# A change to a kernel

A Trainium2 kernel in raw Bass. Each change is traced through the code before it is run; then its result is given, and at the end why.

## The inputs

From the reference program:

~~~python
kernel_name = 'mk_decoder_preln_d2_seqx_r4_1b1cef'
~~~

The reference program's inputs, by name, type and shape:

~~~text
x: float32 [4, 512, 512]
ctx_1024: float32 [4, 512, 256]
L0_attn_Wq: float32 [512, 256]
L0_attn_Wk: float32 [512, 256]
L0_attn_Wkg1: float32 [512, 16]
L0_attn_Wkg2: float32 [16, 256]
L0_attn_bkg2: float32 [256]
L0_attn_Wv: float32 [512, 512]
L0_attn_Wg: float32 [512, 512]
L0_attn_bg: float32 [512]
L0_attn_Wo: float32 [512, 512]
L0_attn_ln1_w: float32 [512]
L0_attn_ln2_w: float32 [512]
L0_attn_W1: float32 [512, 1408]
L0_attn_W3: float32 [512, 1408]
L0_attn_W2: float32 [1408, 512]
L0_xattn_Wq: float32 [128, 256]
L0_xattn_bq: float32 [128]
L0_xattn_Wk: float32 [128, 256]
L0_xattn_bk: float32 [128]
L0_ffn_Wr: float32 [32, 512]
L0_ffn_U: float32 [32, 512, 16]
L0_ffn_V: float32 [32, 16, 512]
L0_ffn_attr: float32 [32, 32]
L0_ffn_Wa: float32 [1, 32]
L1_attn_Wq: float32 [512, 2048]
L1_attn_Wk: float32 [512, 2048]
L1_attn_Wv: float32 [512, 2048]
L1_attn_conv_q_w: float32 [2048, 4]
L1_attn_conv_k_w: float32 [2048, 4]
L1_attn_conv_v_w: float32 [2048, 4]
L1_attn_A_log: float32 [1, 1, 16, 1]
L1_attn_Wfa: float32 [512, 128]
L1_attn_Wfb: float32 [128, 2048]
L1_attn_dt_bias: float32 [2048]
L1_attn_Wb: float32 [512, 16]
L1_attn_Wga: float32 [512, 128]
L1_attn_Wgb: float32 [128, 2048]
L1_attn_o_norm_w: float32 [128]
L1_attn_Wo: float32 [2048, 512]
L1_xattn_Wq: float32 [512, 512]
L1_xattn_bq: float32 [512]
L1_xattn_Wk: float32 [256, 512]
L1_xattn_bk: float32 [512]
L1_xattn_Wv: float32 [256, 512]
L1_xattn_bv: float32 [512]
L1_xattn_Wkv_dca: float32 [256, 1024]
L1_xattn_bkv_dca: float32 [1024]
L1_xattn_qn_w: float32 [32]
L1_xattn_qn_b: float32 [32]
L1_xattn_kn_w: float32 [32]
L1_xattn_kn_b: float32 [32]
L1_xattn_kn_dca_w: float32 [32]
L1_xattn_kn_dca_b: float32 [32]
L1_xattn_Wo: float32 [512, 512]
L1_xattn_bo: float32 [512]
L1_ffn_gate_w: float32 [512, 8]
L1_ffn_w1: float32 [8, 512, 448]
L1_ffn_w2: float32 [8, 448, 512]
L1_ffn_w3: float32 [8, 512, 448]
L1_ffn_sw1: float32 [512, 448]
L1_ffn_sw2: float32 [448, 512]
L1_ffn_sw3: float32 [512, 448]
L1_ffn_expert_bias: float32 [8]
~~~

## The kernel

This version passes the check below. Parts that the changes do not touch are left out, as marked.

~~~python
import math
from contextlib import ExitStack
import concourse.bass as bass
from concourse import mybir
ALU = mybir.AluOpType
ACT = mybir.ActivationFunctionType
AX_X = mybir.AxisListType.X
F32 = mybir.dt.float32
U32 = mybir.dt.uint32
P = 128
B, L, D = 4, 512, 512
TJ = L // P
KD = D // P
NT = B * TJ
# ... lines 15 to 19 left out
        self.of = dict(zip(keys or names, self.sems))
# ... lines 21 to 24 left out
        run = [nums[0], nums[0]]
# ... lines 26 to 36 left out
def rsqrt_small(act, S, src, dst, ready, done):
    act.wait_ge(S[ready], 1)
    act.activation(dst, src, ACT.Ln)
    act.drain()
    act.activation(dst, dst, ACT.Exp, scale=-0.5)
    act.drain().then_inc(S[done], 1)
def layernorm_T(nc, C, S, b, xT, w=None):
    x, xn, ps = C.x, C.xn, C.ps
    with nc.Block() as blk:
        @blk.vector
        def _(dve):
# ... lines 48 to 54 left out
            dve.drain().then_inc(S["ln_var"], 1)
            dve.wait_ge(S["ln_rstd"], 1)
            for j in range(TJ):
                dve.tensor_scalar(xn[:, j, :], x[:, TJ * b + j, :], C.mv[:, j, 0:1], C.rstd[:, j:j + 1],
                                  ALU.subtract, ALU.mult).then_inc(S["ln_xn"], 1)
        @blk.scalar
        def _(act):
            rsqrt_small(act, S, C.var[:, :], C.rstd[:, :], "ln_var", "ln_rstd")
            if w is None:
                for k in range(KD):
                    act.wait_ge(S["ln_tr"], k + 1)
                    act.copy(xT[:, k, :], ps[:, k, :])
        @blk.tensor
        def _(pe):
            if w is None:
                pe.wait_ge(S["ln_xn"], TJ)
                for k in range(KD):
                    for j in range(TJ):
                        mm = pe.transpose(ps[:, k, P * j:P * j + P], xn[:, j, P * k:P * k + P], C.ident[:, :])
                    mm.then_inc(S["ln_tr"], 1)
    if w is not None:
        rmsnorm_T(nc, C, S, xn, xT, w, "r1")
def rmsnorm_T(nc, C, S, src, xT, w, tag):
    ps = C.ps
    with nc.Block() as blk:
        @blk.scalar
        def _(act):
# ... lines 82 to 84 left out
            act.activation(C.var[:, :], C.ss[:, :], ACT.Ln, scale=1.0 / D, bias=C.eps5[:, 0:1])
            act.drain()
            act.activation(C.rstd[:, :], C.var[:, :], ACT.Exp, scale=-0.5).then_inc(S[tag + "_rstd"], 1)
            for k in range(KD):
                act.wait_ge(S[tag + "_tr"], k + 1)
                act.activation(xT[:, k, :], ps[:, k, :], ACT.Copy, scale=w[:, k:k + 1])
        @blk.vector
        def _(dve):
            dve.wait_ge(S[tag + "_rstd"], 1)
            for j in range(TJ):
                dve.tensor_scalar(C.xr[:, j, :], src[:, j, :], C.rstd[:, j:j + 1], None,
# ... lines 96 to 106 left out
LN_SIGNALS = ["ln_var", "ln_rstd", "ln_xn", "ln_tr"]
# ... lines 108 to 131 left out
def gla_layer(nc, C, W):
    H, KH, VH, F = 16, 16, 32, 1408
    FM = F // P
    x, ps, ident = C.x, C.ps, C.ident
    with ExitStack() as ctx:
        def sb(name, shape, dt=F32):
            return ctx.enter_context(nc.sbuf_tensor("g_" + name, shape, dt))
        S = Signals(nc, ctx, ["g_ld"])
# ... lines 140 to 145 left out
        C.xn = xa
        C.xr = sb("xr", [P, TJ, D])
# ... lines 148 to 154 left out
        with ctx2:
# ... lines 156 to 180 left out
            mom = sa("mom", [P, 2, TJ * H])
# ... lines 182 to 208 left out
            with nc.Fori(0, B) as b:
# ... lines 210 to 243 left out
                for t0 in range(0, KD, 2):
# ... lines 245 to 247 left out
                    with nc.Block() as blk:
# ... lines 249 to 323 left out
                        def _(act):
                            for u in range(2):
                                act.wait_ge(St_[u]["gp"], 1)
                                act.activation(dec2[:, u, :], ps[:, 4 * u, :], ACT.Abs, bias=bkg[:, t0 + u:t0 + u + 1])
                                act.drain().then_inc(St_[u]["abs"], 1)
                                act.activation(dec2[:, u, :], dec2[:, u, :], ACT.Exp, scale=-1.0)
                            act.drain()
                            for u in range(2):
                                act.activation(dec2[:, u, :], dec2[:, u, :], ACT.Ln, bias=1.0
                                               ).then_inc(St_[u]["softplus"], 1)
                            for u in range(2):
# ... lines 335 to 338 left out
                                act.mul(kS[:, u, :], ps[:, 4 * u + 2, :], float(VH) ** -0.5).then_inc(s["qk_sb"], 1)
                            for u in range(2):
                                act.wait_ge(St_[u]["summed"], 1)
                                act.activation(dec[:, u, :], dec[:, u, :], ACT.Exp, scale=-1.0 / 16.0
# ... lines 343 to 439 left out
                with nc.Block() as blk:
                    ov = o[:, :, :].rearrange("p j (h d) -> p (j h) d", d=VH)
                    rv = C.xr[:, :, :].rearrange("p j (h d) -> p (j h) d", d=VH)
                    def each(m):
                        return mom[:, m, :].unsqueeze(2).broadcast_to((P, TJ * H, VH))
                    @blk.vector
                    def _(dve):
                        dve.tensor_reduce(mom[:, 0, :], ov, AX_X, ALU.add)
                        dve.drain()
                        dve.tensor_scalar(mom[:, 0, :], mom[:, 0, :], 1.0 / VH, None, ALU.mult)
# ... lines 450 to 454 left out
                        dve.tensor_reduce(mom[:, 1, :], rv, AX_X, ALU.add)
# ... lines 456 to 466 left out
                    def _(act):
                        act.wait_ge(Sn["n_sq"], 1)
                        act.activation(mom[:, 1, :], mom[:, 1, :], ACT.Ln, scale=1.0 / VH, bias=C.eps5[:, 0:1])
                        act.drain()
                        act.activation(mom[:, 1, :], mom[:, 1, :], ACT.Exp, scale=-0.5)
# ... lines 472 to 542 left out
def context_mix(nc, C, W):
    CK = 2
    x, ps, ident = C.x, C.ps, C.ident
    with ExitStack() as ctx:
        def sb(name, shape, dt=F32):
            return ctx.enter_context(nc.sbuf_tensor("m_" + name, shape, dt))
        S = Signals(nc, ctx, ["m_ld"])
        Sb = Signals(nc, ctx, LN_SIGNALS + ["m_ctx", "m_qk", "m_qkc", "m_e", "m_max", "m_exp", "m_p", "m_at", "m_atc",
                                            "m_yy"])
        C.xn = sb("xn", [P, TJ, D])
# ... lines 553 to 567 left out
        with nc.Fori(0, B) as b:
            Sb.fresh()
            layernorm_T(nc, C, Sb, b, xT)
            with nc.Block() as blk:
# ... lines 572 to 598 left out
                def _(act):
                    act.wait_ge(Sb["m_qk"], 1)
                    act.activation(qT[:, :], ps[:, 4, :], ACT.Identity, bias=bq[:, 0:1]).then_inc(Sb["m_qkc"], 1)
                    act.wait_ge(Sb["m_qk"], 2)
                    act.activation(kT[:, :], ps[:, 5, :], ACT.Identity, bias=bk[:, 0:1]).then_inc(Sb["m_qkc"], 1)
                    for m in range(TJ):
                        act.wait_ge(Sb["m_max"], m + 1)
                        act.activation(att[:, m, :], ps[:, m, :], ACT.Exp, bias=mx[:, m:m + 1],
# ... lines 607 to 638 left out
def low_rank_ffn(nc, C, W):
    NS, R, AD = 32, 16, 32
    x, ps, ident = C.x, C.ps, C.ident
    with ExitStack() as ctx:
        def sb(name, shape, dt=F32):
            return ctx.enter_context(nc.sbuf_tensor("f_" + name, shape, dt))
        S = Signals(nc, ctx, ["f_ld", "f_aw"])
        Sb = Signals(nc, ctx, LN_SIGNALS + ["f_sc", "f_scc", "f_max", "f_exp", "f_hu", "f_hg", "f_tr", "f_trc", "f_y"])
        C.xn = sb("xn", [P, TJ, D])
# ... lines 648 to 685 left out
        with nc.Fori(0, B) as b:
            Sb.fresh()
            layernorm_T(nc, C, Sb, b, xT)
            with nc.Block() as blk:
# ... lines 690 to 713 left out
                def _(act):
# ... lines 715 to 718 left out
                    for j in range(TJ):
                        act.activation(e[:, j, :], sc[:, j, :], ACT.Exp, bias=nmx[:, j:j + 1], accum_out=sm[:, j:j + 1])
# ... lines 721 to 762 left out
def delta_attention(nc, C, W):
    LAST = len(LEVELS) - 1
    H, NCH = 16, NT
    TOK = B * L
    x, ps, ident = C.x, C.ps, C.ident
    with ExitStack() as ctx:
        def sb(name, shape, dt=F32):
            return ctx.enter_context(nc.sbuf_tensor("d_" + name, shape, dt))
        S = Signals(nc, ctx, ["d_ld", "d_scr"] + LN_SIGNALS)
# ... lines 772 to 781 left out
        beta_t = sb("beta_t", [P, NCH, H])
        negA = sb("negA", [P, H])
        dtb = sb("dtb", [P, H])
        cw = sb("cw", [P, 3, H, 4])
# ... lines 786 to 794 left out
        with ExitStack() as pre:
# ... lines 796 to 799 left out
            wb = pre.enter_context(nc.sbuf_tensor("d_wb", [P, KD, H], F32))
            betaT = pre.enter_context(nc.sbuf_tensor("d_betaT", [H, TOK], F32))
# ... lines 802 to 804 left out
            with nc.Fori(0, B) as b:
                S.fresh()
                layernorm_T(nc, C, S, b, xTb)
                with nc.Block() as blk:
                    @blk.tensor
                    def _(pe):
                        for n, (w, m) in enumerate(((wfa, P), (wga, P), (wb, H))):
# ... lines 812 to 814 left out
                        for j in range(TJ):
                            for k in range(KD):
                                mm = pe.matmul(ps[:, 3, H * j:H * j + H], xTb[:, k, P * j:P * j + P], wb[:, k, :],
                                               start=(k == 0), stop=(k == KD - 1))
                        mm.then_inc(S["ln_tr"], 1)
                    @blk.scalar
                    def _(act):
                        act.wait_ge(S["ln_tr"], KD + 1)
                        act.copy(f1T[:, bass.ds(L * b, L)], ps[:, 0, :])
                        act.copy(g1T[:, bass.ds(L * b, L)], ps[:, 1, :])
                        act.activation(betaT[:, bass.ds(L * b, L)], ps[0:H, 2, :], ACT.Sigmoid)
                        act.activation(beta_t[:, bass.ds(TJ * b, TJ), :],
                                       ps[:, 3, 0:TJ * H].rearrange("p (j h) -> p j h", h=H), ACT.Sigmoid)
# ... lines 828 to 832 left out
            with nc.Block() as blk:
                @blk.sync
                def _(sp):
                    sp.dma_start(C.scratch[0:H, :], betaT[:, :]).then_inc(S["d_scr"], 16)
                    sp.wait_ge(S["d_scr"], 16)
                @blk.scalar
                def _(act):
                    act.activation(negA[:, :], negA[:, :], ACT.Exp)
                    act.drain().then_inc(S["ln_var"], 1)
                @blk.vector
                def _(dve):
                    dve.wait_ge(S["ln_var"], 1)
# ... lines 845 to 875 left out
        with nc.Block() as blk:
            @blk.sync
            def _(sp):
                load_head(sp, H - 1, S["d_ld"])
# ... lines 880 to 883 left out
        with nc.Fori(0, H) as h:
            Sp.fresh()
            with nc.Block() as blk:
# ... lines 887 to 960 left out
                def _(act):
# ... lines 962 to 976 left out
                    for b in range(B):
                        act.wait_ge(Sp["p_gate"], b + 1)
                        act.activation(seq(dec, b), ps[:, 4 + b, :], ACT.Abs, bias=dtb[:, bass.ds(h, 1)]
                                       ).then_inc(Sp["p_abs"], 1)
                    act.drain()
                    act.activation(dec[:, :], dec[:, :], ACT.Exp, scale=-1.0)
                    copy_raw(0)
                    act.drain()
                    for b in range(B):
                        act.activation(seq(dec, b), seq(dec, b), ACT.Ln, bias=1.0).then_inc(Sp["p_sp"], 1)
                    copy_raw(1)
                    for b in range(B):
                        act.wait_ge(Sp["p_sum"], b + 1)
                        act.activation(seq(dec, b), seq(dec, b), ACT.Exp, scale=negA[:, bass.ds(h, 1)]
                                       ).then_inc(Sp["p_dec"], 1)
                    silu(0)
                    for u in range(2, LU):
                        copy_raw(u)
                        silu(u - 1)
                        if B <= u < 2 * B:
                            b = u - B
                            act.wait_ge(Sp["p_go"], b + 1)
                            act.activation(sg[:, L * b:L * b + L], ps[:, 3, :], ACT.Tanh, scale=0.5
                                           ).then_inc(Sp["p_th"], 1)
                        if u == 2 * B:
                            for b in range(B):
                                act.wait_ge(Sp["p_ss"], b + 1)
                                act.activation(seq(Y_, b), ps[:, 4 + b, :], ACT.Ln, bias=C.eps6[:, 0:1]
                                               ).then_inc(Sp["p_ln"], 1)
                            act.drain()
                            for b in range(B):
                                act.activation(seq(Y_, b), seq(Y_, b), ACT.Exp, scale=-0.5
# ... lines 1009 to 1013 left out
                    for b in range(B):
                        act.wait_ge(Sp["p_vt"], b + 1)
                        for c in range(TJ):
                            a = P * (TJ * b + c)
                            act.activation(vb[:, a:a + P], ps[:, b, P * c:P * c + P], ACT.Copy,
                                           scale=beta_t[:, TJ * b + c, bass.ds(h, 1)])
# ... lines 1020 to 1072 left out
            with nc.Block() as blk:
# ... lines 1074 to 1166 left out
                def _(dve):
                    def mask(l, w):
                        for b in range(B):
                            cs = slice(TJ * b, TJ * b + TJ)
# ... lines 1171 to 1174 left out
                            dve.tensor_tensor(second(M_[:, cs, :], w), packed(bank[:, :, 0, :], w),
                                              packed(maskf[:, l, :].unsqueeze(1).broadcast_to((P, TJ, 64)), w),
                                              ALU.mult)
                            dve.copy_predicated(second(A_[:, cs, :], w),
# ... lines 1179 to 1183 left out
                    for b in range(B):
                        cs = slice(TJ * b, TJ * b + TJ)
                        dve.tensor_tensor(N_[:, cs, :], eye, M_[:, cs, :], ALU.subtract)
                        dve.wait_ge(Sl["l_y"], b + 1)
                        dve.tensor_tensor(T_[:, cs, :], eye, ps[:, 4 + b, :].rearrange("p (c s) -> p c s", c=TJ),
# ... lines 1189 to 1191 left out
                    for l in range(1, LAST + 1):
# ... lines 1193 to 1196 left out
                        for b in range(B):
                            cs = slice(TJ * b, TJ * b + TJ)
# ... lines 1199 to 1203 left out
                            elif l < LAST:
                                for n in blocks(w):
                                    two = slice(n + w, n + 2 * w)
                                    op = dve.tensor_scalar(T_[two, cs, n:n + w], bank[two, :, n:n + w], -1.0, None,
                                                           ALU.mult)
                            else:
                                op = dve.tensor_scalar(N_[0:w, cs, w:], bank[0:w, :, w:], -1.0, None, ALU.mult)
# ... lines 1211 to 1213 left out
                def _(act):
                    act.activation(fac[:, 2, :], sumq[:, :], ACT.Ln, bias=C.eps6[:, 0:1])
                    act.drain()
                    act.activation(fac[:, 0, :], fac[:, 2, :], ACT.Exp, scale=-0.5, bias=C.lnsd[:, 0:1])
                    for l in range(1, LAST + 1):
                        w = LEVELS[l]
                        for b in range(B):
                            cs = slice(TJ * b, TJ * b + TJ)
                            bank = ps[:, 4 + b, :].rearrange("p (c s) -> p c s", c=TJ)
                            act.wait_ge(Sl["l_y"], B * l + b + 1)
                            if w < 32:
                                op = act.activation(halves(of(Y_, b), w)[0], halves(ps[:, 4 + b, :], w)[0], ACT.Copy,
                                                    scale=rowm[:, l:l + 1])
                            else:
                                for n in blocks(w):
                                    two = slice(n + w, n + 2 * w)
                                    op = act.copy(Y_[two, cs, n:n + w], bank[two, :, n:n + w])
# ... lines 1231 to 1263 left out
            with nc.Block() as blk:
# ... lines 1265 to 1349 left out
                def _(act):
                    for c in range(TJ):
                        for b in range(B):
                            act.wait_ge(Sr["r_u"], B * c + b + 1)
                            if c >= 1:
                                act.wait_ge(Sr["r_o"], B * (c - 1) + b + 1)
                                act.wait_ge(Sr["r_st"], B * (c - 1) + b + 1)
                            act.copy(U_(b), ps[:, b, P:2 * P]).then_inc(Sr["r_uc"], 1)
                        for b in range(B):
                            act.wait_ge(Sr["r_o"], B * c + b + 1)
                            act.copy(Y_[:, TJ * b + c, :], ps[:, 4 + b, 0:P]).then_inc(Sr["r_oc"], 1)
                        act.drain()
                        for b in range(B):
                            cc = TJ * b + c
                            act.activation(A_[:, cc, :], Y_[:, cc, :], ACT.Square, accum_out=fac[:, 1, cc:cc + 1])
                    act.drain().then_inc(Sr["r_ms"], 1)
                    act.wait_ge(Sr["r_var"], 1)
                    act.activation(fac[:, 2, :], fac[:, 1, :], ACT.Ln, scale=1.0 / P, bias=C.eps6[:, 0:1])
# ... lines 1368 to 1374 stand in the diff
    dve.drain()
# ... lines 1376 to 1388 stand in the diff
        dve.tensor_scalar(xn(j), C.x[:, j, :], C.mva[:, j, 0:1], C.rstda[:, j:j + 1],
                          ALU.subtract, ALU.mult).then_inc(S["ln_xn"], 1)
def cross_attention(nc, C, W):
    H, HD, CK, NM, G4 = 16, 32, 2, L - 16, 4
    NG = NT * G4
    x, ps, ident = C.x, C.ps, C.ident
    PROLOGUE = [("T", 0), ("V", 0), ("V", 1), ("K", 0), ("K", 1), ("K", 2), ("K", 3), ("Q", 0), ("V", 2), ("V", 3),
                ("KT", 0), ("KT", 1), ("KT", 2), ("KT", 3), ("QT", 0)]
    def slots(G):
        t, s = divmod(G, G4)
        a, z = [(("T", t + 1), ("K", t + TJ)), (("Q", t + 1), None), (("KT", t + TJ), ("Y", t - 1)),
                (("QT", t + 1), ("V", t + TJ))][s]
        real = lambda i: i if i is not None and 0 <= i[1] < NT else None
        return real(a), real(z)
    STEPS = NG + 3
    ORDER = PROLOGUE + [i for G in range(STEPS) for i in slots(G) if i is not None]
    MADE = {i: n + 1 for n, i in enumerate(ORDER)}
    BANK = {i: n % 8 if n < len(PROLOGUE) else 7 for n, i in enumerate(ORDER)}
    OF_ACT = ("T", "KT", "QT")
    TAKEN = {}
    for i in ORDER:
        mine = i[0] in OF_ACT
        TAKEN[i] = 1 + sum((o[0] in OF_ACT) == mine for o in TAKEN)
    BEFORE, last = {}, {}
    for i in ORDER:
        BEFORE[i] = last.get(BANK[i])
        last[BANK[i]] = i
    FIRST = [("K", 0), ("K", 1), ("K", 2), ("K", 3), ("Q", 0)]
    NORM = {i: n for n, i in enumerate(i for i in ORDER if i[0] in ("K", "Q"))}
    def taken(i):
        return "w_act" if i[0] in OF_ACT else "w_dve"
    with ExitStack() as ctx:
        def sb(name, shape, dt=F32):
# ... lines 1422 to 1428 stand in the diff
        xT = sb("xT", [P, 2, KD, P])
        wq = sb("wq", [P, KD, D])
        wkv = sb("wkv", [P, CK, 2 * D])
        wdc = sb("wdc", [P, CK, 2 * D])
        wo = sb("wo", [P, KD, D])
        bq = sb("bq", [P, D])
        bkv = sb("bkv", [P, 2 * D])
        bdc = sb("bdc", [P, 2 * D])
        bk3 = sb("bk3", [P, 2, D])
        bo = sb("bo", [P, D])
        nw = sb("nw", [P, 6])
        isd = sb("isd", [P, 2])
        hm = sb("hm", [P, 6, 64])
        cT = sb("cT", [P, 2, CK, 3 * P])
        c3 = sb("c3", [P, 2, 2, CK, P])
        raw = sb("raw", [P, 6, D])
        sq = sb("sq", [P, 2, D])
        mom = sb("mom", [P, 2, H])
# ... lines 1447 to 1463 left out
        def raw_of(i):
            return raw[:, i[1] % TJ if i[0][0] == "K" else TJ + i[1] % 2, :]
        def heads(ap):
            return ap.rearrange("p (h d) -> p h d", d=HD)
        kh = lambda ap: ap.rearrange("p (h e) -> p h e", e=2 * HD)[:, :, 0:HD]
        vh = lambda ap: ap.rearrange("p (h e) -> p h e", e=2 * HD)[:, :, HD:]
        S.fresh()
        with nc.Block() as blk:
            @blk.sync
            def _(sp):
                def context(b):
                    src = W["ctx_1024"].rearrange("b (k p) n -> b p k n", p=P)[b]
                    if b >= 2:
                        sp.wait_ge(S["w_made"], MADE[("V", TJ * (b - 2) + TJ - 1)])
# ... lines 1478 to 1492 left out
            def _(pe):
                def item(i):
# ... lines 1495 to 1499 left out
                    if kind == "T":
                        pe.wait_ge(S["ln_xn"], t + 1)
                        for k in range(KD):
                            mm = pe.transpose(bank[:, P * k:P * k + P], xn_of(t)[:, P * k:P * k + P], ident[:, :])
                    elif kind == "Q":
                        if t == 0:
                            pe.wait_ge(S["x_cen"], 3)
                        pe.wait_ge(S["w_act"], TAKEN[("T", t)])
                        for k in range(KD):
                            mm = pe.matmul(bank, xT[:, t % 2, k, :], wq[:, k, :], start=(k == 0), stop=(k == KD - 1))
                    elif kind in ("K", "V"):
                        if t == 0:
                            pe.wait_ge(S["x_w0"], 32)
                            if kind == "K":
                                pe.wait_ge(S["x_cen"], 1)
                        if t == TJ - 1:
                            pe.wait_ge(S["x_w1"], 32)
                            if kind == "K":
# ... lines 1518 to 1520 left out
                        cols = kh if kind == "K" else vh
                        own = slice(0, D) if kind == "K" else slice(D, 2 * D)
# ... lines 1523 to 1530 left out
                    elif kind in ("KT", "QT"):
                        pe.wait_ge(S["x_nrm"], NORM[(kind[0], t)] + 1)
# ... lines 1533 to 1540 left out
                    mm.then_inc(S["w_made"], 1)
                def scores(G):
                    t, g = divmod(G, G4)
                    b = t // TJ
                    if g == 0:
                        pe.wait_ge(S["w_act"], TAKEN[("QT", t)])
                        if t % TJ == 0:
                            pe.wait_ge(S["w_act"], TAKEN[("KT", t + TJ - 1)])
                    if G == 0:
                        pe.wait_ge(S["w_dve"], TAKEN[("V", TJ - 1)])
                    else:
                        pe.wait_ge(S["x_exp"], G4 * G)
                    for u in range(G4):
                        r = slice(HD * u, HD * u + HD)
                        mm = pe.matmul(ps[:, u, :], qT[r, t % 2, g, :], kT[r, b % 2, g, :], start=True, stop=True)
                    mm.then_inc(S["x_s"], 1)
                def mix(G):
# ... lines 1558 to 1564 left out
                    if g == 0 and t % TJ == 0:
                        pe.wait_ge(S["w_dve"], TAKEN[("V", t + TJ - 1)])
                    pe.transpose(ps[:, 6, P:2 * P], rs[:, G % 2, :], ident[:, :])
                    for n in range(TJ):
                        for u in range(G4):
                            h = G4 * g + u
                            mm = pe.matmul(ps[HD * u:HD * u + HD, 6, 0:P], v[:, b % 2, n, HD * h:HD * h + HD],
# ... lines 1572 to 1592 left out
                    if 2 <= G < NG + 2:
                        mix(G - 2)
                    if one is not None:
                        item(one)
                    if 1 <= G <= NG:
                        turn(G - 1, 2)
                        turn(G - 1, 3)
                    if two is not None:
                        item(two)
            @blk.scalar
            def _(act):
                def evict(i):
                    kind, t = i
                    b, j = divmod(t, TJ)
                    bank = ps[:, BANK[i], :]
                    act.wait_ge(S["w_made"], MADE[i])
# ... lines 1609 to 1623 stand in the diff
                            op = act.activation(kT[:, b % 2, :, NM:L], kv[:, :, n:P], ACT.Identity,
                                                scale=nw[:, 4:5], bias=nw[:, 5:6])
                    op.then_inc(S["w_act"], 1)
                def square(i):
                    m = NORM[i]
                    act.wait_ge(S["w_dve"], TAKEN[i])
# ... lines 1630 to 1641 stand in the diff
                        if G >= 2:
                            act.wait_ge(S["x_pt"], G4 * (G - 2) + u + 1)
                        act.activation(pr[:, G % 2, u, 0:NM], ps[:, u, 0:NM], ACT.Exp, bias=nm[:, G % 2, u:u + 1],
                                       accum_out=sm[:, G % 2, u:u + 1]).then_inc(S["x_exp"], 1)
                def turned(G, u):
                    if 0 <= G < NG:
                        act.wait_ge(S["x_pt"], G4 * G + u + 1)
                        if G >= 2:
                            act.wait_ge(S["x_mix"], G - 1)
                        act.copy(pT[:, G % 2, u, :], ps[:, 4, :]).then_inc(S["x_pta"], 1)
                act.dma_start(isd[:, :], W["c_isd"]).then_inc(S["x_w2"], 16)
                act.dma_start(bkv[:, 0:D], everywhere(W["L1_xattn_bk"])).then_inc(S["x_w2"], 16)
                act.dma_start(bkv[:, D:2 * D], everywhere(W["L1_xattn_bv"])).then_inc(S["x_w2"], 16)
                act.dma_start(bq[:, :], everywhere(W["L1_xattn_bq"])).then_inc(S["x_w2"], 16)
                act.dma_start(bdc[:, 0:2 * D], everywhere(W["L1_xattn_bkv_dca"])).then_inc(S["x_w2"], 16)
                act.dma_start(wq[:, :, :], rows(W["L1_xattn_Wq"])).then_inc(S["x_w1"], 16)
# ... lines 1658 to 1668 stand in the diff
                for G in range(STEPS):
                    one, two = slots(G)
                    t, g = divmod(G, G4)
                    for u in range(G4):
                        exps(G, u)
                    if G < NG:
                        act.wait_ge(S["x_ed"], G + 1)
                        act.activation(ed[:, G % 2, :, :], ed[:, G % 2, :, :], ACT.Exp).then_inc(S["x_ede"], 1)
                    turned(G - 1, 0)
                    if one is not None and one[0] in OF_ACT:
                        evict(one)
# ... lines 1680 to 1691 stand in the diff
                    dve.tensor_reduce(hm[:, m, 0:n], ap, AX_X, ALU.add)
                    dve.drain()
                    dve.scalar_tensor_tensor(ap, hm[:, m, 0:n].unsqueeze(2).broadcast_to((P, n, HD)), -1.0 / HD, ap,
                                             ALU.mult, ALU.add)
                def evict(i):
                    kind, t = i
                    b, j = divmod(t, TJ)
                    bank = ps[:, BANK[i], :]
                    dve.wait_ge(S["w_made"], MADE[i])
                    if kind == "Y":
                        dve.wait_ge(S["x_bo"], t + 1)
                        op = dve.tensor_tensor(x[:, t, :], x[:, t, :], bank, ALU.add)
                    elif kind == "Q":
                        op = dve.tensor_tensor(raw_of(i), bank, bq[:, :], ALU.add)
                    elif kind == "K":
                        if t >= TJ:
                            dve.wait_ge(S["w_made"], MADE[("KT", t - TJ)])
                        bias = kh(bkv[:, :]) if j < TJ - 1 else heads(bk3[:, 0, :])
                        op = dve.tensor_tensor(heads(raw_of(i)), heads(bank), bias, ALU.add)
                    else:
                        bias = vh(bkv[:, :]) if j < TJ - 1 else heads(bk3[:, 1, :])
                        op = dve.tensor_tensor(heads(v[:, b % 2, j, :]), heads(bank), bias, ALU.add)
                    op.then_inc(S["w_dve"], 1)
                def squares(i):
                    m = NORM[i]
                    dve.wait_ge(S["x_sq"], m + 1)
                    if m >= 2:
                        dve.wait_ge(S["x_nrm"], m - 1)
                    dve.tensor_reduce(mom[:, m % 2, :], heads(sq[:, m % 2, :]), AX_X, ALU.add).then_inc(S["x_red"], 1)
                def dca_scale(G):
# ... lines 1722 to 1727 left out
                    dve.tensor_copy(heads(rs[:, s, :]), rsm[:, s, :].unsqueeze(2).broadcast_to((P, G4, HD)))
                    dve.drain()
                    dve.tensor_tensor(ratio[:, s, :], smd[:, s, :], sm[:, s, :], ALU.mult).then_inc(S["x_ratio"], 1)
                def maxima(G):
                    s = G % 2
                    dve.wait_ge(S["x_s"], G + 1)
# ... lines 1734 to 1736 left out
                    for u in range(G4):
                        dve.tensor_reduce(nm[:, s, u:u + 1], ps[:, u, 0:NM], AX_X, ALU.max, negate=True
                                          ).then_inc(S["x_max"], 1)
                    dve.drain()
                    dve.tensor_reduce(nmd[:, s, :], sd[:, s, :, :], AX_X, ALU.max, negate=True).then_inc(S["x_nmd"], 1)
                def mixed(G):
                    t, g = divmod(G, G4)
                    dve.wait_ge(S["x_mix"], G + 1)
                    if g == 0 and t >= 2:
                        dve.wait_ge(S["w_made"], MADE[("Y", t - 2)])
# ... lines 1747 to 1754 left out
                    dve.tensor_copy(pT[:, G % 2, u, :], ps[:, 5, :]).then_inc(S["x_ptd"], 1)
                dve.memset(c3[:, :, :, :, :], 0.0)
                dve.drain().then_inc(S["x_zero"], 1)
                ln_stats(dve, C, S, 0)
                ln_norm(dve, C, S, 0, xn_of)
                dve.wait_ge(S["x_w0"], 32)
                for k in range(CK):
                    centre(k, kh(wkv[:, k, :]), H)
                dve.drain().then_inc(S["x_cen"], 1)
                dve.wait_ge(S["x_w2"], 16 * 29)
                centre(2, kh(bkv[:, :]), H)
                centre(3, heads(bq[:, :]), H)
                centre(4, heads(bdc[:, 0:D]), H)
                dve.drain()
                for n, part in ((0, kh(bkv[:, :])), (1, vh(bkv[:, :]))):
                    own = slice(D * n, D * n + D)
# ... lines 1771 to 1777 stand in the diff
                dve.drain().then_inc(S["x_cen"], 1)
                centre(5, wq[:, :, :].rearrange("p k (h d) -> p (k h) d", d=HD), 4 * H)
                dve.drain().then_inc(S["x_cen"], 1)
                for i in (("V", 0), ("V", 1), ("K", 0), ("K", 1)):
                    evict(i)
                squares(("K", 0))
                evict(("K", 2))
                squares(("K", 1))
                evict(("K", 3))
                squares(("K", 2))
                evict(("Q", 0))
                squares(("K", 3))
                squares(("Q", 0))
                evict(("V", 2))
                evict(("V", 3))
                for G in range(STEPS):
# ... lines 1794 to 1809 left out
                    if g == 1 and ("K", t + TJ) in NORM:
                        squares(("K", t + TJ))
                    if g == 2 and ("Q", t + 1) in NORM:
                        squares(("Q", t + 1))
                    if t // TJ + 1 < B:
                        if t % TJ == 1 and g == 3:
                            ln_stats(dve, C, S, t // TJ + 1)
                        if t % TJ == 2 and g == 1:
                            dve.wait_ge(S["w_made"], MADE[("T", t + 1)])
                            ln_norm(dve, C, S, t // TJ + 1, xn_of)
            @blk.gpsimd
            def _(pool):
                def square(i):
                    kind, t = i
                    m = NORM[i]
                    src = raw_of(i)
                    pool.wait_ge(S["w_dve"], TAKEN[i])
                    if m >= 2:
                        pool.wait_ge(S["x_red"], m - 1)
                    pool.tensor_tensor(sq[:, m % 2, :], src, src, ALU.mult).then_inc(S["x_sq"], 1)
                def scale(i):
# ... lines 1831 to 1839 stand in the diff
                for G in range(STEPS):
                    t, g = divmod(G, G4)
                    if G < NG:
                        s = G % 2
                        pool.wait_ge(S["x_nmd"], G + 1)
                        if G >= 2:
                            pool.wait_ge(S["x_pr"], G - 1)
                        pool.tensor_tensor(ed[:, s, :, :], sd[:, s, :, :],
                                           nmd[:, s, :].unsqueeze(2).broadcast_to((P, G4, 16)), ALU.add
                                           ).then_inc(S["x_ed"], 1)
                        pool.wait_ge(S["x_ratio"], G + 1)
                        pool.tensor_tensor(pr[:, s, :, NM:L], ed[:, s, :, :],
                                           ratio[:, s, :].unsqueeze(2).broadcast_to((P, G4, 16)), ALU.mult
                                           ).then_inc(S["x_pr"], 1)
                    if g == 0 and t < NT:
                        pool.wait_ge(S["ln_xn"], t + 1)
                        pool.tensor_tensor(x[:, t, :], x[:, t, :], bo[:, :], ALU.add).then_inc(S["x_bo"], 1)
                    if g == 0 and ("K", t + TJ) in NORM:
                        square(("K", t + TJ))
                    if g == 1 and ("Q", t + 1) in NORM:
                        square(("Q", t + 1))
                    if g == 1 and ("K", t + TJ) in NORM:
# ... lines 1862 to 1867 stand in the diff
    TS = 256
    NR = 2 * TOK // TS + E - 1
    NS = TOK // TS
    FIRST = 5
    TILES = [(s, None) for s in range(FIRST)] + [(None, i) for i in range(NR)] + [(s, None) for s in range(FIRST, NS)]
    LAST = len(TILES) - 1
    MISC = [i for b in range(B) for i in [("T", b, k) for k in range(KD)] + [("G", b)]] + [("R", b) for b in range(B)] + ["C"]
    MADE = {i: n + 1 for n, i in enumerate(MISC)}
    BANK = {i: 6 + n % 2 for n, i in enumerate(MISC)}
    SORTED = MISC.index(("R", 0))
    SLOTS = 8
    x, ps, ident = C.x, C.ps, C.ident
    with ExitStack() as ctx:
        def sb(name, shape, dt=F32):
            return ctx.enter_context(nc.sbuf_tensor("e_" + name, shape, dt))
        S = Signals(nc, ctx, ["ln_var", "ln_rstd", "ln_xn", "e_ld", "e_sw", "m_made", "m_act", "m_dve", "e_max", "e_exp",
# ... lines 1884 to 1934 left out
        with nc.Block() as blk:
# ... lines 1936 to 1991 left out
            def _(pe):
# ... lines 1993 to 1998 left out
                def normed(b):
                    for k in range(KD):
                        bank = ready(("T", b, k))
                        if k == 0:
                            pe.wait_ge(S["ln_xn"], TJ * b + TJ)
# ... lines 2004 to 2094 left out
            def _(act):
# ... lines 2096 to 2103 left out
                def exps(b):
                    act.wait_ge(S["e_max"], b + 1)
                    for j in range(TJ * b, TJ * b + TJ):
                        act.activation(e[:, j, :], sc[:, j, :], ACT.Exp, bias=nmx[:, j:j + 1], accum_out=sm[:, j:j + 1])
# ... lines 2108 to 2111 left out
                        act.wait_ge(S["e_te"], 1)
                    ex = act.value_load(teu[0:1, i:i + 1], min_val=0, max_val=E - 1)
                    if i >= 2:
                        act.wait_ge(Se["ex_h"], 2 * FM * (FIRST + i - 1))
                    act.dma_start(w3[slot][:, :, :], W["L1_ffn_w3"][bass.ds(ex, 1)].rearrange("a (k p) n -> p (a k) n", p=P)
                                  ).then_inc(Se[f"ex_w13_{slot}"], 16)
                def turned(i):
                    for h in range(2):
                        act.wait_ge(Se["ex_tr"], 2 * i + h + 1)
                        if i >= 2 and h == 0:
                            act.wait_ge(Se["ex_h"], 2 * FM * (FIRST + i - 1))
                        act.copy(xs[:, i % 2, 2 * h:2 * h + 2, :].rearrange("p k t -> p (k t)"), ps[:, 6 + h, :]
                                 ).then_inc(Se["ex_xt"], 1)
                def silus(n):
                    for c in range(FM * n, FM * n + FM):
                        act.wait_ge(Se["ex_h"], 2 * c + 1)
# ... lines 2128 to 2145 stand in the diff
                exps(2)
                silus(1)
                exps(3)
                for n in range(2, LAST + 1):
                    silus(n)
                    if n == 2:
                        gate_weights(0)
                        gate_weights(1)
                    if TILES[n][1] is not None and TILES[n][1] + 2 < NR:
                        gate_weights(TILES[n][1] + 2)
                    if n < LAST and TILES[n + 1][1] is not None:
                        turned(TILES[n + 1][1])
            @blk.vector
            def _(dve):
                def choose(b):
                    cs = slice(TJ * b, TJ * b + TJ)
                    dve.wait_ge(S["m_act"], evicted(("G", b))[1])
                    dve.tensor_reduce(nmx[:, cs], sc[:, cs, :], AX_X, ALU.max, negate=True)
                    dve.drain().then_inc(S["e_max"], 1)
                    dve.wait_ge(S["e_exp"], b + 1)
                    dve.reciprocal(sm[:, cs], sm[:, cs])
                    dve.drain()
                    dve.tensor_tensor(e[:, cs, :], e[:, cs, :], sm[:, cs].unsqueeze(2).broadcast_to((P, TJ, E)), ALU.mult)
                    dve.drain()
                    dve.tensor_tensor(bi[:, cs, :], e[:, cs, :], eb[:, :].unsqueeze(1).broadcast_to((P, TJ, E)), ALU.add)
# ... lines 2171 to 2177 left out
                    dve.tensor_copy(idxf[:, cs, :], idx[:, :, 0:2])
                    dve.drain()
                    for r in range(2):
                        dve.tensor_tensor(oh[:, cs, r, :], iota[:, 0:E].unsqueeze(1).broadcast_to((P, TJ, E)),
                                          idxf[:, cs, r:r + 1].broadcast_to((P, TJ, E)), ALU.is_equal)
                    dve.drain()
                    dve.tensor_tensor(sel[:, cs, :], oh[:, cs, 0, :], oh[:, cs, 1, :], ALU.add)
                    for r in range(2):
                        dve.tensor_tensor(prod[:, :, r, :], oh[:, cs, r, :], e[:, cs, :], ALU.mult)
# ... lines 2187 to 2190 left out
                    dve.tensor_reduce(s2[:, cs, :], prod[:, :, :, :], AX_X, ALU.add)
# ... lines 2192 to 2197 left out
                def tiles_of():
                    dve.wait_ge(S["m_made"], MADE["C"])
                    dve.tensor_copy(cnt[:, :], ps[:, BANK["C"], 0:E]).then_inc(S["m_dve"], 1)
# ... lines 2201 to 2209 left out
                    dve.scalar_tensor_tensor(pos[:, :, :], tb[:, :].unsqueeze(1).broadcast_to((P, NT, E)), float(TS),
# ... lines 2211 to 2279 left out
                dve.tensor_scalar(thr[:, :], iota[:, 0:E], float(TS), None, ALU.mult)
# ... lines 2281 to 2294 left out
                ranked(2)
                ranked(3)
                tiles_of()
                for n in range(2, LAST + 1):
                    for m in range(FM):
                        gated(n, m)
                        if n in (2, 3):
                            scored(FM * (n - 2) + m)
                    added(n - 1)
                    if n == LAST:
                        dve.drain()
                        for t in range(NT - 4):
                            gathered(t)
                added(LAST)
                dve.drain()
                for t in range(NT - 4, NT):
# ... lines 2311 to 2316 stand in the diff
                    pool.wait_ge(S["e_row"], n + 1)
                    pool.indirect_dma_start(
                        C.rows_in, bass.IndirectOffsetOnAxis(ap=posu[:, r, j:j + 1], axis=0),
                        xn[:, j, :] if r else rows_[:, j % 4, :], None
                        ).then_inc(S["e_sctx" if r else f"e_sct{j % 4}"], 16)
                for slot in range(2):
                    pool.wait_ge(Se[f"ex_yst_{slot}"], 16 * ((NR - slot + 1) // 2))
                for t in range(NT):
                    for r in range(2):
                        q = 2 * t + r
                        if q >= NT:
                            pool.wait_ge(Se["ex_add"], (q - NT) // 2 + 1)
                        pool.indirect_dma_start(
                            xn[:, q % NT, :], None, C.rows_out,
                            bass.IndirectOffsetOnAxis(ap=posu[:, r, t:t + 1], axis=0)).then_inc(Se[f"ex_ga{q % NT}"], 16)
def program(nc, W, out, scratch, stages):
    with ExitStack() as ctx:
        C = Chip()
        sb = lambda name, shape: ctx.enter_context(nc.sbuf_tensor(name, shape, F32))
        C.x = sb("x", [P, NT, D])
        C.ident = sb("ident", [P, P])
        C.ones = sb("ones", [P, P])
        C.st = sb("st", [P, TJ, 6])
        C.mv = sb("mv", [P, TJ, 2])
        C.var = sb("var", [P, TJ])
        C.ss = sb("ss", [P, TJ])
        C.rstd = sb("rstd", [P, TJ])
        C.eps5 = sb("eps5", [P, 1])
        C.eps6 = sb("eps6", [P, 1])
        C.lnsd = sb("lnsd", [P, 1])
        C.ps = ctx.enter_context(nc.psum_tensor("ps", [P, 8, 512], F32))
        C.mva = ctx.enter_context(nc.sbuf_tensor("mva", [P, NT, 2], F32))
        C.rstda = sb("rstda", [P, NT])
        C.zero = sb("zero", [P, D // 2])
        C.cleared = ctx.enter_context(nc.semaphore("cleared"))
        C.scratch = scratch
        C.rows_in = nc.dram_tensor("rows_in", (23 * 256, D), F32).ap()
        C.rows_out = nc.dram_tensor("rows_out", (23 * 256, D), F32).ap()
        S = Signals(nc, ctx, ["x_in"])
        xv = W["x"].rearrange("b (j p) d -> p (b j) d", p=P)
        C.out = out.rearrange("b (j p) d -> p (b j) d", p=P)
        with nc.Block() as blk:
            @blk.sync
            def _(sp):
                for b in range(B):
                    sp.dma_start(C.x[:, TJ * b:TJ * b + TJ, :], xv[:, TJ * b:TJ * b + TJ, :]).then_inc(S["x_in"], 16)
                sp.dma_start(C.ident[:, :], W["c_ident"]).then_inc(S["x_in"], 16)
                sp.wait_ge(S["x_in"], 16 * (B + 1))
            @blk.vector
            def _(dve):
                dve.memset(C.ones[:, :], 1.0)
                dve.memset(C.zero[:, :], 0.0)
                dve.memset(C.eps5[:, :], 1e-5)
                dve.memset(C.eps6[:, :], 1e-6)
                dve.memset(C.lnsd[:, :], LOG_RSQRT_P)
        for stage in stages:
            stage(nc, C, W)
def shape_constants():
    import numpy as np
    mask = np.zeros((P, len(LEVELS), P // 2), np.float32)
    second = np.zeros((P, len(LEVELS)), np.float32)
    for l, w in enumerate(LEVELS):
        second[:, l] = np.arange(P) // w % 2
        t = np.arange(P).reshape(-1, 2, w)[:, 1, :].reshape(-1)
        mask[:, l, :] = (np.arange(P)[:, None] // (2 * w) == t[None, :] // (2 * w)) & (second[:, l:l + 1] == 0)
    heads = np.kron(np.eye(4), np.ones((32, 32))).astype(np.float32)
    return {"c_heads": heads, "c_ident": np.eye(P, dtype=np.float32), "c_mask": mask, "c_masku": mask.astype(np.uint32),
            "c_tri": np.triu(np.ones((P, P), np.float32), 1),
            "c_rowm": second, "c_rown": second - 1, "c_iota": np.arange(32, dtype=np.float32),
            "c_isd": np.stack([np.arange(P) < P - 16, np.arange(P) >= P - 16], 1).astype(np.float32)}
def kernel(**inputs):
# ... lines 2388 to 2422 left out
~~~

## The check

Each version is built for the chip and then run in the instruction-level simulator with its race detector on. The run must end, and the outputs must be finite and agree with the reference within bounds. A version can fail by a data race, a semaphore race, a deadlock, NaN or inf, wrong values, a read of memory that it has not written, or a refusal by the build. The simulator fills memory that was never written with NaN and refuses most reads of bytes that still belong to an earlier tile.

## Change 1, to the kernel above

~~~diff
--- before.py
+++ after.py
@@ -1368,7 +1368,6 @@
                     act.drain()
                     act.activation(fac[:, 1, :], fac[:, 2, :], ACT.Exp, scale=-0.5)
                     act.drain().then_inc(Sr["r_rs"], 1)
-LN_ALL = ["ln_var", "ln_rstd", "ln_xn", "ln_tr", "ln_ev"]
 def ln_stats(dve, C, S, b):
     for j in range(TJ * b, TJ * b + TJ):
         dve.bn_stats(C.st[:, j % TJ, :], C.x[:, j, :])
@@ -1376,13 +1375,10 @@
     for j in range(TJ * b, TJ * b + TJ):
         dve.bn_aggr(C.mva[:, j, :], C.st[:, j % TJ, :])
     dve.drain().then_inc(S["ln_var"], 1)
-def ln_rstd(act, C, S, b):
+def ln_rstd(pool, C, S, b):
     cs = slice(TJ * b, TJ * b + TJ)
-    act.wait_ge(S["ln_var"], b + 1)
-    act.activation(C.rstda[:, cs], C.mva[:, cs, 1], ACT.Ln, bias=C.eps5[:, 0:1])
-    act.drain()
-    act.activation(C.rstda[:, cs], C.rstda[:, cs], ACT.Exp, scale=-0.5)
-    act.drain().then_inc(S["ln_rstd"], 1)
+    pool.wait_ge(S["ln_var"], b + 1)
+    pool.tensor_scalar(C.rstda[:, cs], C.mva[:, cs, 1], 1e-5, -0.5, ALU.add, ALU.pow).then_inc(S["ln_rstd"], 1)
 def ln_norm(dve, C, S, b, xn):
     dve.wait_ge(S["ln_rstd"], b + 1)
     for j in range(TJ * b, TJ * b + TJ):
@@ -1422,7 +1418,7 @@
             return ctx.enter_context(nc.sbuf_tensor("a_" + name, shape, dt))
         S = Signals(nc, ctx, ["ln_var", "ln_rstd", "ln_xn", "x_w0", "x_w1", "x_w2", "x_w3", "x_ctx0", "x_ctx1", "x_cen",
                               "x_zero", "x_nw",
-                              "w_made", "w_act", "w_dve", "x_sq", "x_red", "x_rstd", "x_nrm", "x_s", "x_max", "x_nmd",
+                              "w_made", "w_act", "w_dve", "x_sq", "x_red", "x_nrm", "x_s", "x_max", "x_nmd",
                               "x_ed", "x_exp", "x_ede", "x_ratio", "x_pr", "x_pt", "x_pta", "x_ptd", "x_mix", "x_ot",
                               "x_bo"])
         xn = sb("xn", [P, TJ, D])
@@ -1609,15 +1605,13 @@
                     if kind == "T":
                         op = act.copy(xT[:, t % 2, :, :].rearrange("p k n -> p (k n)"), bank)
                     elif kind == "QT":
-                        if t == 0:
-                            act.wait_ge(S["x_nw"], 1)
                         op = act.activation(qT[:, t % 2, :, :].rearrange("p k n -> p (k n)"), bank, ACT.Identity,
                                             scale=nw[:, 0:1], bias=nw[:, 1:2])
                     else:
                         kv = bank.rearrange("p (k n) -> p k n", n=P)
                         n = P - 16 if j == TJ - 1 else P
                         if t == 0:
-                            act.wait_ge(S["x_w2"], 16 * 29)
+                            act.wait_ge(S["x_nw"], 1)
                         op = act.activation(kT[:, b % 2, :, P * j:P * j + n], kv[:, :, 0:n], ACT.Identity,
                                             scale=nw[:, 2:3], bias=nw[:, 3:4])
                         if n < P:
@@ -1630,12 +1624,6 @@
                     if m >= 2:
                         act.wait_ge(S["x_red"], m - 1)
                     act.activation(sq[:, m % 2, :], raw_of(i), ACT.Square).then_inc(S["x_sq"], 1)
-                def rstd(i):
-                    m = NORM[i]
-                    act.wait_ge(S["x_red"], m + 1)
-                    act.activation(mom[:, m % 2, :], mom[:, m % 2, :], ACT.Ln, scale=1.0 / HD, bias=C.eps6[:, 0:1])
-                    act.drain()
-                    act.activation(mom[:, m % 2, :], mom[:, m % 2, :], ACT.Exp, scale=-0.5).then_inc(S["x_rstd"], 1)
                 def exps(G, u):
                     if G < NG:
                         act.wait_ge(S["x_max"], G4 * G + u + 1)
@@ -1658,11 +1646,9 @@
                 for n, name in enumerate(("qn_w", "qn_b", "kn_w", "kn_b", "kn_dca_w", "kn_dca_b")):
                     for r in range(4):
                         act.dma_start(nw[HD * r:HD * r + HD, n:n + 1], W["L1_xattn_" + name]).then_inc(S["x_w2"], 16)
-                ln_rstd(act, C, S, 0)
                 evict(("T", 0))
                 for i in FIRST:
                     square(i)
-                    rstd(i)
                 for j in range(TJ):
                     evict(("KT", j))
                 evict(("QT", 0))
@@ -1680,12 +1666,6 @@
                     turned(G - 1, 2)
                     if two is not None and two[0] in OF_ACT:
                         evict(two)
-                    if g == 1 and ("K", t + TJ) in NORM:
-                        rstd(("K", t + TJ))
-                    if g == 2 and ("Q", t + 1) in NORM:
-                        rstd(("Q", t + 1))
-                    if t % TJ == 2 and g == 0 and t // TJ + 1 < B:
-                        ln_rstd(act, C, S, t // TJ + 1)
             @blk.vector
             def _(dve):
                 def centre(m, ap, n):
@@ -1771,7 +1751,10 @@
                     dve.tensor_scalar(bdc[:, own], bdc[:, own], isd[:, 1:2], None, ALU.mult)
                     dve.drain()
                     dve.scalar_tensor_tensor(heads(bk3[:, n, :]), part, isd[:, 0:1], heads(bdc[:, own]), ALU.mult, ALU.add)
-                dve.tensor_scalar(nw[:, 0:2], nw[:, 0:2], float(HD) ** -0.5, None, ALU.mult).then_inc(S["x_nw"], 1)
+                dve.tensor_scalar(nw[:, 1:2], nw[:, 1:2], float(HD) ** -0.5, None, ALU.mult)
+                for n in (2, 4):
+                    dve.tensor_scalar(nw[:, n:n + 1], nw[:, n:n + 1], float(HD) ** 0.5, None, ALU.mult)
+                dve.drain().then_inc(S["x_nw"], 1)
                 dve.wait_ge(S["x_w1"], 32)
                 for k in range(CK):
                     centre(k, heads(wdc[:, k, 0:D]), H)
@@ -1831,9 +1814,12 @@
                     kind, t = i
                     m = NORM[i]
                     src = heads(raw_of(i))
-                    pool.wait_ge(S["x_rstd"], m + 1)
+                    pool.wait_ge(S["x_red"], m + 1)
+                    pool.tensor_scalar(mom[:, m % 2, :], mom[:, m % 2, :], HD * 1e-6, -0.5, ALU.add, ALU.pow)
+                    pool.drain()
                     pool.tensor_tensor(src, src, mom[:, m % 2, :].unsqueeze(2).broadcast_to((P, H, HD)), ALU.mult
                                        ).then_inc(S["x_nrm"], 1)
+                ln_rstd(pool, C, S, 0)
                 for i in FIRST:
                     scale(i)
                 pool.wait_ge(S["x_w3"], 32)
@@ -1862,6 +1848,8 @@
                         scale(("K", t + TJ))
                     if g == 2 and ("Q", t + 1) in NORM:
                         scale(("Q", t + 1))
+                    if t % TJ == 2 and g == 0 and t // TJ + 1 < B:
+                        ln_rstd(pool, C, S, t // TJ + 1)
 def expert_ffn(nc, C, W):
     E, F, TOK = 8, 448, B * L
     FM, FP = 4, 112
@@ -2128,18 +2116,14 @@
                         if c >= 2:
                             act.wait_ge(Se["ex_g"], c - 1)
                         act.activation(sl[:, c % 2, :], ps[0:FP, 2 * (c % 2), 0:TS], ACT.Silu).then_inc(Se["ex_sl"], 1)
-                ln_rstd(act, C, S, 0)
-                ln_rstd(act, C, S, 1)
                 normed(0)
                 scores(0)
-                ln_rstd(act, C, S, 2)
                 normed(1)
                 scores(1)
                 exps(0)
                 silus(0)
                 normed(2)
                 scores(2)
-                ln_rstd(act, C, S, 3)
                 normed(3)
                 scores(3)
                 exps(1)
@@ -2311,6 +2295,8 @@
                     gathered(t)
             @blk.gpsimd
             def _(pool):
+                for b in range(B):
+                    ln_rstd(pool, C, S, b)
                 pool.wait_ge(C.cleared, 16 * 3)
                 pool.wait_ge(S["e_te"], 1)
                 for n, (j, r) in enumerate(PAIRS):
~~~

### Trace

1. The hunks in order:
 - `LN_ALL` is deleted, and `ln_rstd` moves from `act` to `pool`: Ln, drain, Exp, drain on `C.rstda[:, cs]` becomes one `tensor_scalar` with ADD 1e-5 and POW -0.5.
 - `x_rstd` leaves the cross-attention signal list.
 - `evict` on ACT: `x_nw` is waited on at KT 0 instead of QT 0, and KT 0 loses its direct `x_w2` wait.
 - ACT's `rstd(i)` is deleted, with its calls in the prologue and loop, and so are ACT's `ln_rstd` calls.
 - DVE's scaling of `nw`: column 1 by HD^-0.5, columns 2 and 4 by HD^0.5, then a drain that increments `x_nw`.
 - Pool `scale(i)`: waits on `x_red`, raises `mom` to -0.5 in place, drains, multiplies. `ln_rstd(pool, 0)` goes before `FIRST`; later ones go at the end of the iteration with t%4==2, g==0.
 - `expert_ffn`: four ACT `ln_rstd` calls go, and Pool runs four at its start.

2. Legality of the new Pool operands. `C.rstda[:, cs]` and `C.mva[:, cs, 1]` are both [128, 4] fp32 in SBUF; `mom[:, m % 2, :]` is [128, 16] in SBUF. No PSUM operand appears, so the Trainium skill's GPSIMD rule (no PSUM access) is kept. Whether POW is accepted there is a property of the instruction that the Trainium skill does not state. The two-op immediate form is that of an ordinary `tensor_scalar`. It remains a residual build risk, not a demonstrated fault.

3. Arithmetic of LayerNorm. The old form is exp(-0.5 ln(var + 1e-5)); the new one is (var + 1e-5)^-0.5. These are equal.

4. Arithmetic of the QK norm. `mom` holds the sum of squares s over HD = 32. Old factor: (s/32 + 1e-6)^-0.5. New factor: (s + 32e-6)^-0.5, which is the old one divided by sqrt(32). For K, the weights are columns 2 (`kn_w`) and 4 (`kn_dca_w`); both gain sqrt(32), and biases 3 and 5 stay. For Q, the old weight and bias were both times 32^-0.5. The weight now needs 32^-0.5 · 32^0.5 = 1, so column 0 is untouched, and the bias in column 1 still gets 32^-0.5. Each column matches `("qn_w", "qn_b", "kn_w", "kn_b", "kn_dca_w", "kn_dca_b")`.

5. Is `nw` read before it is scaled? ACT evicts KT 0, 1, 2, 3, then QT 0. KT 0 waits on `x_nw` >= 1, and every later user follows on ACT. Columns 4 and 5 are first read by KT 3, also later. DVE increments `x_nw` on a drain after the three scalings, which follow its own `dve.wait_ge(S["x_w2"], 16 * 29)`. The 29 are 5 earlier DMAs (`isd`, two `bkv`, `bq`, `bdc`) plus 24 for `nw`, so columns 0, 3 and 5, written only by DMA, are ordered through DVE. The three DVE writes are to disjoint columns, so they need no drain between them.

6. Can the moved `x_nw` wait deadlock? DVE reaches it after waits on `x_w0`, `x_w2` and `ln_rstd`. ACT issues its `x_w2` DMAs before `evict(("T", 0))`, and Pool issues the first `ln_rstd` before any `scale`. ACT reaches KT 0 only after `square(("Q", 0))`, which waits on a DVE eviction that itself follows `x_nw`. No cycle.

7. The prologue by hand, m = 0 to 4. DVE `ln_stats` gives `ln_var` = 1; Pool gives `ln_rstd` = 1; DVE normalises; PE makes T 0; ACT evicts it. DVE evicts V0, V1, K0, K1: `w_dve` = 4, and TAKEN of K0 is 3. ACT squares m=0, `x_sq` = 1, then m=1 with TAKEN 4. It no longer waits for an rstd between. m=1 writes `sq` slot 1, free. m=2 waits on `x_red` >= 1, so slot 0 has been reduced, and on K2's eviction, which DVE does after `squares(("K", 0))`. m=3 waits on `x_red` >= 2. m=4 (Q0) waits on `x_red` >= 3, and DVE's K2 reduction precedes `squares(("K", 3))`. All are met.
 DVE `squares` at m=2 waits on `x_nrm` >= 1, given by Pool scale 0, which waits on `x_red` >= 1. That is already posted. No cycle.

8. Races on `mom` and `raw`. `mom[0]`: DVE writes at m=0 and increments `x_red`; Pool waits on 1, rewrites, drains, and reads; its multiply increments `x_nrm`. DVE writes slot 0 again at m=2 only after `x_nrm` >= 1. The pow-to-multiply dependency is on the same partitions and has `pool.drain()` between. The in-place multiply of `raw_of(i)` needs ACT's square read finished: `x_red` m+1 follows `x_sq` m+1, which that square posts. PE's KT waits on `x_nrm`. Closed.

9. A middle trip, t=2. At G=8 Pool does `square(("K", 6))`, then `ln_rstd` for b=1, waiting on `ln_var` >= 2. DVE posted that at G=7 (t%4==1, g==3). DVE's `ln_norm` for b=1 comes at the end of G=9, after `squares(("K", 6))`. That reduction already waits on Pool's square of G=8, so the new wait sits just one instruction beyond an existing one in Pool's order. Lines 1794 to 1809, with the place of `dca_scale`, are left out; however, Pool must pass `x_ratio` >= 9 before both the square and `ln_rstd`, so the new edge adds nothing that the K 6 edge lacks.
 Pool's `scale(("K", 6))` at G=9 waits on the reduction DVE makes before `ln_norm`. Formerly it waited on ACT, which waited on that same reduction, so the chain has become shorter.

10. The last trips. `ln_rstd` calls occur at t = 2, 6, 10 for b = 1, 2, 3; t = 14 has 14//4+1 = 4, excluded. K(t+4) exists at t = 6 and 10 too (K10, K14), so step 9 holds. `ln_rstd` totals 4, as DVE waits for. In the tail Q15 is scaled at t=14, g=2 with `x_red` from DVE at the same trip.

11. Removed ACT waits: did other ACT work lean on `x_red` or `ln_var`? The loop's `exps`, `turned` and `evict` carry `x_max`, `x_pt`, `x_mix` and `w_made` waits. The removed waits came only at some g, so they could not protect per-G buffers. Pool's first loop square (m=5) uses `sq` slot 1, last written by ACT at m=3, and waits on `x_red` >= 4. Covered.

12. Completion of `ln_rstd`: the increment is on the `tensor_scalar` itself. The Trainium skill says of GPSIMD that an instruction completes when its writes have landed on all eight cores, so DVE's read of `rstda` is ordered. `mva` is ordered by the drain that posts `ln_var`.

13. `expert_ffn`. Pool runs b = 0 to 3 before `C.cleared` and `e_te`. Each wait needs only DVE's `ln_stats(b)`. DVE's call lines are left out; on the printed lines nothing shows that a stats call waits for Pool's later scatter work. The slices of `rstda` are disjoint. ACT's `normed(b)` calls remain, fed through PE, which waits on `ln_xn` >= 4b+4.

14. Leftover names: every printed use of `x_rstd` is removed, and no printed line uses `LN_ALL`. Left-out lines could, but the visible later signal lists spell their names out.

15. Weighing: no fault was met. The riskiest access is the in-place power on `mom` shared with DVE, closed by `x_nrm` in `squares` and by `pool.drain()`. The remaining doubt is the build's acceptance of POW on Pool. The forecast is a pass.

Verdict before the run: it passes the check (chance of passing: 88 in 100).

### Result

The version was refused by the build.

~~~text
AssertionError: tensor_scalar on nc.gpsimd: op0=add and op1=pow must each be one of bypass, add, subtract, mult, max, min, is_equal, is_gt, is_ge, is_le, is_lt, the Pool engine's TENSOR_SCALAR op set (neuron-cc: NCC_IXCG966 "Instruction engine check failed (Pool)"; a bit-vector op pair is a Vector-engine-only form there, NCC_IBIR766). not_equal and the bit-vector ops run on nc.vector.tensor_scalar; divide, pow, mod and abs_max on neither engine's tensor_scalar
  line 2359, in program: stage(nc, C, W)
  line 1803, in cross_attention: @blk.gpsimd
  line 1822, in _: ln_rstd(pool, C, S, 0)
  line 1381, in ln_rstd: pool.tensor_scalar(C.rstda[:, cs], C.mva[:, cs, 1], 1e-5, -0.5, ALU.add, ALU.pow).then_inc(S["ln_rstd"], 1)
~~~

## Trying a fix

Steps 2 and 15 left POW on Pool as a doubt. The message settles it: `nc.gpsimd` refuses the pair `op0=add`, `op1=pow`, and says that neither engine's `tensor_scalar` takes pow. Line 1381 is the new body of `ln_rstd`, reached from line 1822 in `cross_attention`. The same slip stands in `scale(i)`, where `mom` is raised to -0.5, and the four calls in `expert_ffn` would meet it too. A repair has to supply x^-0.5 from accepted Pool operations. Returning Ln and Exp to ACT would undo the change, so Pool keeps the work. A step function of `is_ge` and `mult` gives a seed within a factor 1.6 of the root; five Newton steps, y(1.5 - 0.5·a·y²), then refine it.

~~~diff
--- before.py
+++ after.py
@@ -1376,8 +1376,28 @@
         dve.bn_aggr(C.mva[:, j, :], C.st[:, j % TJ, :])
     dve.drain().then_inc(S["ln_var"], 1)
+def rsqrt_pool(pool, a, y, t):
+    pool.drain()
+    pool.tensor_scalar(y, a, 0.0, 320.0, ALU.mult, ALU.add)
+    for k in range(-8, 11):
+        pool.tensor_scalar(t, a, 4.0 ** k, -0.625 * 2.0 ** -k, ALU.is_ge, ALU.mult)
+        pool.drain()
+        pool.tensor_tensor(y, y, t, ALU.add)
+        pool.drain()
+    for _ in range(5):
+        pool.tensor_tensor(t, y, y, ALU.mult)
+        pool.drain()
+        pool.tensor_tensor(t, t, a, ALU.mult)
+        pool.drain()
+        pool.tensor_scalar(t, t, -0.5, 1.5, ALU.mult, ALU.add)
+        pool.drain()
+        op = pool.tensor_tensor(y, y, t, ALU.mult)
+        pool.drain()
+    return op
 def ln_rstd(pool, C, S, b):
     cs = slice(TJ * b, TJ * b + TJ)
     pool.wait_ge(S["ln_var"], b + 1)
-    pool.tensor_scalar(C.rstda[:, cs], C.mva[:, cs, 1], 1e-5, -0.5, ALU.add, ALU.pow).then_inc(S["ln_rstd"], 1)
+    pool.tensor_scalar(C.ss[:, :], C.mva[:, cs, 1], 1e-5, None, ALU.add)
+    rsqrt_pool(pool, C.ss[:, :], C.rstda[:, cs], C.var[:, :])
+    pool.drain().then_inc(S["ln_rstd"], 1)
 def ln_norm(dve, C, S, b, xn):
     dve.wait_ge(S["ln_rstd"], b + 1)
@@ -1441,4 +1461,5 @@
         sq = sb("sq", [P, 2, D])
         mom = sb("mom", [P, 2, H])
+        rsq = sb("rsq", [P, 2, H])
         v = sb("v", [P, 2, TJ, D])
         qT = sb("qT", [P, 2, KD, P])
@@ -1816,7 +1837,7 @@
                     src = heads(raw_of(i))
                     pool.wait_ge(S["x_red"], m + 1)
-                    pool.tensor_scalar(mom[:, m % 2, :], mom[:, m % 2, :], HD * 1e-6, -0.5, ALU.add, ALU.pow)
-                    pool.drain()
-                    pool.tensor_tensor(src, src, mom[:, m % 2, :].unsqueeze(2).broadcast_to((P, H, HD)), ALU.mult
+                    pool.tensor_scalar(mom[:, m % 2, :], mom[:, m % 2, :], HD * 1e-6, None, ALU.add)
+                    rsqrt_pool(pool, mom[:, m % 2, :], rsq[:, 0, :], rsq[:, 1, :])
+                    pool.tensor_tensor(src, src, rsq[:, 0, :].unsqueeze(2).broadcast_to((P, H, HD)), ALU.mult
                                        ).then_inc(S["x_nrm"], 1)
                 ln_rstd(pool, C, S, 0)
~~~

Only accepted operations remain, and a drain separates each dependent pair. The seed keeps y·sqrt(a) between 0.625 and 1.25 from 4^-9 to 4^11, which covers both epsilons; the fifth step leaves only rounding error. Semaphore counts stay as they were. New risks are 128 bytes per partition for `rsq`, reuse of `C.ss` and `C.var`, which left-out lines likely leave alone in these stages, and statistics above the range. An older ordering fault could also surface. A pass is likelier than not. Chance of passing: 77 in 100.

The patched version passed the check.

The run confirms that Pool accepts the new instructions, that `rsq` fits and that the values agree with the reference; the patched version was not run on a chip. The patch cures the fault at both places and keeps the work on Pool. It gives up the single instruction for a long drained sequence, in which the last drain in `ln_rstd` adds no ordering and only carries the increment, since `rsqrt_pool` already ends in a drain, and it relies on a bounded range. No run tested `ln_rstd` and `scale(i)` separately.

## Why change 1 failed

The deciding rule comes from the message: every op of a Pool `tensor_scalar` must be in a listed set, and pow is outside it. Before the change, ACT took the inverse square root with `ACT.Ln` and `ACT.Exp`, so these lines never asked Pool for a power. The build stopped at the first use, in `ln_rstd`, before it reached the one in `scale(i)`.

On a chip. The build refuses this version, so no program exists and nothing reaches a chip.

The trace in hindsight. Step 2 went wrong. It checked shapes and memory, then left POW as a residual risk on the ground that "The two-op immediate form is that of an ordinary `tensor_scalar`". The ops themselves, `ALU.add, ALU.pow` on `pool`, were the thing to test. The printed lines gave grounds for suspicion: no printed line of the passing kernel uses `ALU.pow`, its printed inverse square roots go through `ACT.Ln` and `ACT.Exp`, and its printed Pool arithmetic uses only `ALU.mult` and `ALU.add`. That is a ground for doubt, not proof; the list itself is in the message.

Step 15 named the in-place power on `mom` as riskiest for its ordering, when the op decided the case, and 88 was too high with that doubt open.

Step 11 says the removed ACT waits "came only at some g"; that is true of the loop, but the prologue also called `rstd(i)` for every item of `FIRST`. Step 7 covers those trips, so nothing follows from it. The refusal did not test the ordering steps. The patched version keeps the semaphore waits that they traced and passes with the race detector on.

To carry over. When arithmetic moves to another engine, check each ALU op against what that engine's instruction of that form accepts, not only its operands' shapes and memory: here pow is refused in `tensor_scalar` on Pool, while the patched version builds the same root from `is_ge`, `mult` and `add`.
